# A change to a kernel

A Trainium2 kernel in raw Bass. Each change is traced through the code before it is run; then its result is given, and at the end why.

## The inputs

The reference program's inputs, by name, type and shape:

~~~text
x: float32 [100000, 16]
src: int32 [50000]
dst: int32 [50000]
edge_attr_2: float32 [50000, 2]
edge_attr_8: float32 [50000, 8]
edge_weight: float32 [50000]
node_vec1: float32 [100000, 1]
L0_gnn_weight: float32 [16]
L0_gnn_self_loop_weight: float32 []
L1_gnn_weight: float32 [4, 4, 16, 16]
L2_gnn_ln_g_n: float32 [16]
L2_gnn_ln_b_n: float32 [16]
L2_gnn_We_n: float32 [8, 128]
L2_gnn_be_n: float32 [128]
L2_gnn_Wr_n: float32 [16, 8]
L2_gnn_b_n: float32 [8]
L2_gnn_ln_g_r: float32 [16]
L2_gnn_ln_b_r: float32 [16]
L2_gnn_We_r: float32 [8, 128]
L2_gnn_be_r: float32 [128]
L2_gnn_Wr_r: float32 [16, 8]
L2_gnn_b_r: float32 [8]
L3_gnn_W_msg_tp: float32 [16, 8, 16]
L3_gnn_W_msg_lin: float32 [16, 16]
L3_gnn_W_upd_tp: float32 [16, 16, 16]
L3_gnn_W_upd_lin: float32 [16, 16]
~~~

## The kernel

This version passes the check below. Parts that the changes do not touch are left out, as marked.

~~~python
import concourse.bass as bass
from concourse import mybir
from contextlib import ExitStack
P = 128
N, E, D = 100000, 50000, 16
COLS = 784
NPAD = P * COLS
BC = 14
NB = COLS // BC
BW = BC * D
CH = 112
NCH = COLS // CH
CW = CH * D
PER = CH // BC
FULL = N // COLS
LAST = N - FULL * COLS
WIDE = FULL // 16 * 16
ET = E // P
REST = E - ET * P
EC = 392
VS, GS = 14, 28
NAT = ET + 1
T = 448
G = 8
GROUPS = T // G
RING = 4
ROUNDS = GROUPS // RING
FD, FS = 21, 13
D_EW, D_SRC, D_LO, D_HI, D_REV, D_FWD = 0, 1, 2, 3, 4, 12
S_FWD, S_UV, S_DST, S_LO, S_HI = 0, 8, 10, 11, 12
T2 = 8
A9 = T2 + 1
HALF = 8
ZW = 448
EPS = 1e-5
class Steps:
    def __init__(self, eng, sem):
        self.eng, self.sem, self.base, self.turn, self.per, self.k = eng, sem, 0, 0, 0, 0
    def begin(self, turn, per):
        self.turn, self.per, self.k = turn, per, 0
    def end(self, turns):
        assert self.k == self.per, (self.k, self.per)
        self.base += self.per * turns
        self.begin(0, 0)
    def close(self):
        self.base += self.k
        self.begin(0, 0)
    def did(self, instruction):
        self.k += 1
        instruction.then_inc(self.sem, 1)
    def settle(self):
        self.eng.wait_ge(self.sem, self.turn * self.per + (self.base + self.k))
def build_gnn(nc, x_in, src_in, dst_in, attr2_in, attr8_in, attr8_rev_in, ew_in, w0_in, slw_in, w1_in,
# ... lines 54 to 57 left out
    ALU, ACT, AX = mybir.AluOpType, mybir.ActivationFunctionType, mybir.AxisListType
    NORM_MSG = float((D * T2) ** -0.5)
    NORM_UPD = float((D * D) ** -0.5)
    NORM_LIN = float(D ** -0.5)
    ctx = ExitStack()
    with ctx:
        def sb(name, shape, dt=f32):
            return ctx.enter_context(nc.sbuf_tensor(name, shape, dt))
        def sem(name):
            return ctx.enter_context(nc.semaphore(name))
        table = nc.dram_tensor("table", (NPAD, D), f32)
        rec_by = [nc.dram_tensor("edges_by_dst", (P * T, FD), f32),
                  nc.dram_tensor("edges_by_src", (P * T, FS), f32)]
        scan = [nc.dram_tensor(f"scan{s}", (P, T * BW), f32) for s in range(2)]
        x = sb("x", [P, COLS * D])
        h = sb("h", [P, COLS * D])
        natD = sb("natD", [P, NAT * FD])
        natS = sb("natS", [P, NAT * FS])
        work = sb("work", [P, 9216])
        ident = sb("ident", [P, P])
# ... lines 78 to 85 left out
        keep = [sb(f"keep{s}", [P, T]) for s in range(2)]
# ... lines 87 to 105 left out
        at = 0
        def stage(words, dt=f32):
            nonlocal at
            at += words
            ap = x[:, at - words:at]
            return ap.bitcast(dt) if dt != f32 else ap
# ... lines 112 to 115 left out
        OH = h[:, 0:NB * EC // 2].bitcast(bf16).rearrange("p (j u) -> p j u", j=NB)
        JG = NB * GS
# ... lines 118 to 130 left out
        at_lo = [work[:, i * 1024:(i + 1) * 1024] for i in range(2)]
        spread = [work[:, 2048 + i * G * BW:2048 + (i + 1) * G * BW] for i in range(2)]
# ... lines 133 to 136 left out
        def late(words):
            nonlocal nat_at
            nat_at += words
            return natD[:, nat_at - words:nat_at]
# ... lines 141 to 144 left out
        Wfin = late(P)
# ... lines 146 to 148 left out
        prod = late(2048)
        rootT = late(4 * P)
        rootH = late(2 * P)
        W4 = W1
        uA, tA = prod[:, 0:CW], prod[:, 0:CW]
        assert nat_at <= NAT * FD, nat_at
        sq2 = natS[:, 0:CW]
        small2 = natS[:, 4096:4096 + 4 * CH]
        wide = [natS[:, i * 1024:(i + 1) * 1024] for i in range(4)]
        rt = work[:, 0:2 * CW]
        tC, tD = work[:, 2 * CW:3 * CW], work[:, 3 * CW:4 * CW]
        halves = [work[:, 4 * CW + i * 512:4 * CW + (i + 1) * 512] for i in range(4)]
        psK = ctx.enter_context(nc.psum_tensor("psK", [P, 2048], f32))
        psX = ctx.enter_context(nc.psum_tensor("psX", [P, 2048], f32))
        psT = psX[:, 0:512]
# ... lines 164 to 167 left out
        psQ = [psX[:, 0:1024], psX[:, 1024:2048]]
# ... lines 169 to 204 left out
        run_out = [sem(f"out{p}") for p in range(2)]
# ... lines 206 to 208 left out
                 ("floor", "center2", "square2", "varsum2"), ("scaled", "mixed", "varsum"),
                 ("scaled", "mixed", "relu", "floor", "center2", "square2", "varsum2")]
        nd = [{n: sem(f"n{l}_{n}") for n in nnames if n not in lacks[l]} for l in range(4)]
        unames = ("loadA", "filled", "emptied", "prod", "used", "half", "preact", "silu", "resid", "done")
        up = {n: sem(f"u_{n}") for n in unames}
        root_s = {n: sem(f"r_{n}") for n in ("rows", "rowsS", "sums", "added")}
        def v3(ap, f=D):
            return ap.rearrange("p (u f) -> p u f", f=f)
        def node_rows(t):
            return t.ap().rearrange("(p c) f -> p (c f)", p=P)
        def slots(s):
            return rec_by[s].ap().rearrange("(p t) f -> p (t f)", p=P)
        def at_chunk(t, c):
            return t[:, c * CW:(c + 1) * CW]
        FIELDS = [FD, FS]
        ORDER = [0, 1, 0, 1]
        LO, HI, ROW = [D_LO, S_LO], [D_HI, S_HI], [D_SRC, S_DST]
        def field(l, k, f, n=1):
            F = FIELDS[ORDER[l]]
            return v3(rec[k][:, 0:G * F], F)[:, :, f:f + n]
        GATHERED = 16 * G
        PAST_GATHERED = [l * ROUNDS * GATHERED for l in range(4)]
        PAST_REC = [l * ROUNDS * 16 for l in range(4)]
        PAST_OUT = [l * (GROUPS // 2) * 16 for l in range(4)]
        MASKS = 12
        CLEARED = 12
        IDS = 16 * 4
        ATTRS = 16 * 8
        SMALL = 16 * 2
        WEIGHTS = 16 * (2 + 8 * 13)
        LATE = 16 * 9
        NATIVE = 16 * NAT
        BLOCKS = [(0, 2), (2, 2), (4, 2), (6, 1)]
        QUADS = CH // 4
        DEEP = 4
        LAG = DEEP - 1
        PARTS = [(0, 4), (4, 3), (7, 4), (11, 3)]
        def bank_T(c, j):
            return 4 * c + j if c < 2 else 16 + 12 * (c - 2) + j
        def bank_S(c, j):
            return 8 + 12 * c + j if c < NCH - 1 else 4 + 12 * c + j
        def bank_U(c, j):
            return bank_S(c, j) + 4
        def products(q):
            return (wide[q % DEEP].rearrange("p (u k i) -> p u k i", k=D, i=D),
                    halves[q % DEEP].rearrange("p (u k i) -> p u k i", k=D, i=D // 2))
        block = ctx.enter_context(nc.Block())
        @block.sync
        def _(sp):
            def load(o, i, signal):
                sp.dma_start(o, i).then_inc(signal, 16)
            sp.wait_ge(cleared, CLEARED)
            with nc.allow_non_contiguous_dma(reason="the last column of edges and small weights"):
                for t, a in zip(ids, (dst_in, src_in)):
# ... lines 263 to 269 left out
                def empty(s):
                    sp.dma_start(slots(s).rearrange("p (k w) -> p k w", w=ZW),
                                 zeros[:, None, :].to_broadcast([P, FIELDS[s] * T // ZW, ZW]))\
                        .then_inc(zeroed[s], 16)
                empty(0)
                load(w0[:, :], w0_in[None, :].to_broadcast([P, D]), small_in)
                load(slw1[:, :], slw_in[None, :].to_broadcast([P, 1]), small_in)
                sp.wait_ge(unstaged, 1)
                sp.wait_ge(copied, 6)
                for a, b in ((0, WIDE), (WIDE, FULL)):
                    load(x[a:b, :], x_in[a * COLS:b * COLS, :].rearrange("(p c) f -> p (c f)", c=COLS), x_in_sem)
# ... lines 281 to 299 left out
                for l in range(4):
                    s, e = ORDER[l], ed[l]
                    F = FIELDS[s]
                    def fetch(k, g):
                        sp.dma_start(rec[k][:, 0:G * F], slots(s)[:, bass.ds(g * (G * F), G * F)])\
                            .then_inc(rec_in[k], 16)
                    def keep_run(k, g):
                        sp.wait_ge(e["run"], G * g + G)
                        sp.dma_start(scan[l % 2].ap()[:, bass.ds(g * (G * BW), G * BW)], acc[k % 2])\
                            .then_inc(run_out[k % 2], 16)
                    if l < 2:
                        sp.wait_ge(placed[l], NATIVE)
                    for k in range(RING):
                        fetch(k, k)
# ... lines 314 to 317 left out
                    def refill(k, g):
                        sp.wait_ge(e["spread"], g + 1)
                        sp.wait_ge(e["lo"], g + 1)
                        fetch(k, g + RING)
                    refill(0, 0)
# ... lines 323 to 331 left out
                    for p in range(2):
                        sp.wait_ge(run_out[p], PAST_OUT[l] + 16 * (GROUPS // 2))
                    for c in range(NCH):
                        if l < 3:
                            if c >= 2:
                                sp.wait_ge(nd[l + 1]["took" if l else "mixed"], c - 1)
                            to, signal = tin[c % 2], nd[l + 1][f"load{c % 2}"]
                        else:
                            if c >= 1:
                                sp.wait_ge(up["filled"], bank_T(c - 1, 3) + 1)
                            to, signal = tA, up["loadA"]
                        for j in range(0, PER):
                            t = sp.value_load(last[s][0:1, bass.ds(j + c * PER, 1)], min_val=0, max_val=T - 1)
                            sp.dma_start(to[:, bass.ds(j * BW, BW)], scan[l % 2].ap()[:, bass.ds(t * BW, BW)])\
                                .then_inc(signal, 16)
        @block.gpsimd
        def _(pool):
            pool.memset(ident[:, :], 0.0).then_inc(masks, 1)
            pool.memset(lower[:, :], 1.0).then_inc(masks, 1)
            pool.memset(rowmask[:, :], 1.0).then_inc(masks, 1)
            pool.memset(padmask[:, :], 1.0).then_inc(masks, 1)
            pool.memset(allones[:, :], 1.0).then_inc(masks, 1)
            pool.iota(iota1[:, :], pattern=[[1, P]], base=1, channel_multiplier=0,
                      allow_small_or_imprecise_dtypes=True).then_inc(masks, 1)
            pool.iota(iotaT, pattern=[[1, T]], base=0, channel_multiplier=0,
                      allow_small_or_imprecise_dtypes=True).then_inc(masks, 1)
            pool.wait_ge(masks, 4)
            pool.affine_select(out=ident[:, :], in_=ident[:, :], compare_op=ALU.not_equal, fill=1.0, base=0,
# ... lines 360 to 369 left out
            def place(s):
                F, nat = FIELDS[s], (natD, natS)[s]
                pool.wait_ge(zeroed[s], 16)
                pool.wait_ge(copied, 6)
                for v in range(VS):
                    pool.wait_ge(places[s], v + 1)
                    for u in range(v * GS, min(v * GS + GS, NAT)):
                        n = REST if u == ET else P
                        pool.indirect_dma_start(
                            out=rec_by[s].ap(), out_offset=bass.IndirectOffsetOnAxis(ap=pos[s][0:n, u:u + 1], axis=0),
                            in_=nat[0:n, u * F:(u + 1) * F], in_offset=None).then_inc(placed[s], 16)
# ... lines 381 to 385 left out
                def gather(k, i, first=False):
                    pool.wait_ge(rec_in[k], i * 16 + (PAST_REC[l] + 16))
                    if not first:
                        pool.wait_ge(used, i * RING + (k - RING + 1))
                    for u in range(G):
                        pool.indirect_dma_start(
                            out=rows[k][:, u * D:(u + 1) * D], out_offset=None, in_=table.ap(),
                            in_offset=bass.IndirectOffsetOnAxis(
                                ap=rec[k][:, u * F + f:u * F + f + 1].bitcast(i32), axis=0))\
                            .then_inc(gath[k], 16)
# ... lines 396 to 403 left out
            def finish(c):
                xs = x[:, bass.ds(c * CW, CW)]
                pool.wait_ge(up["emptied"], bank_U(c, 3) + 1)
                pool.wait_ge(up["resid"], c + 1)
                nc.gpsimd.tensor_tensor(xs, xs, tC, ALU.add).then_inc(up["done"], 1)
            def update(c, first):
                xs = x[:, bass.ds(c * CW, CW)]
                for q in range(QUADS):
                    if q == 17 and not first:
                        finish(c - 1)
                    if q == 21:
                        nc.gpsimd.tensor_tensor(xs, xs, h[:, bass.ds(c * CW, CW)], ALU.add).then_inc(up["resid"], 1)
                    w, hf = products(q)
                    pool.wait_ge(up["used"], c * QUADS + (q + 1))
                    nc.gpsimd.tensor_tensor(hf, w[:, :, :, 0:8], w[:, :, :, 8:16], ALU.add).then_inc(up["half"], 1)
# ... lines 419 to 422 left out
        def _(pe):
            pe.wait_ge(masks, MASKS)
            def count(s):
# ... lines 426 to 428 left out
                for w, ps in ((allones, psX), (lower, psK)):
# ... lines 430 to 434 left out
                    k.then_inc(counted, 1)
                pe.wait_ge(places[s], VS)
                nc.tensor.transpose(psK[:, 0:P], first128, ident[:, :]).then_inc(firstT, 1)
                pe.wait_ge(hits, s + 1)
                nc.tensor.matmul(psK[:, 512:512 + T], onesf, hitT, start=True, stop=True).then_inc(firstT, 1)
            count(0)
            count(1)
            pe.wait_ge(kept, 2)
            def spin(n):
                for _ in range(n):
                    nc.tensor.matmul(psT[:, 256:512], ident[:, :], keep[0][:, 0:256], start=True, stop=True)
            for l in range(4):
                e = ed[l]
                if l == 1:
                    pe.wait_ge(expanded, 1)
                if l == 1:
                    parts = [(0, 32 * m, 32, W1[:, m * 512:(m + 1) * 512]) for m in range(4)]
# ... lines 452 to 458 left out
                def sums_of(q, tiles):
                    par = q % 2
                    for t in tiles:
                        o = t // 2 * 512 + t % 2 * BW
                        nc.tensor.matmul(psK[:, o:o + BW], at_lo[par][:, t * P:(t + 1) * P],
                                         spread[par][:, t * BW:(t + 1) * BW], start=True, stop=True)\
                            .then_inc(e["summed"], 1)
                def sums(i, k, half, first=False):
                    q = i * RING + (k - 1)
                    if half == 0:
                        pe.wait_ge(e["spread"], q + 1)
                        pe.wait_ge(e["lo"], q + 1)
                    if not first:
                        pe.wait_ge(e["run"], q * G + (4 * half + 4 - G))
                    sums_of(q, range(4 * half, 4 * half + 4))
                def late_product(g, m):
                    s, row, high, w = parts[m]
                    if g == 1:
                        pe.wait_ge(e["used"], m + 1)
                    elif g > 1:
                        pe.wait_ge(e["run"], (g - 2) * G + 2 * (m - 1))
                    nc.tensor.matmul(psK[:, (m - 2) * 512:(m - 2) * 512 + w.shape[1]],
                                     featT[row:row + high, s * P:(s + 1) * P], w[row:row + high, :],
                                     start=True, stop=True).then_inc(e["prod"], 1)
                def upper_sums(g):
                    pe.wait_ge(e["spread"], g)
                    pe.wait_ge(e["lo"], g)
                    if g > 1:
                        pe.wait_ge(e["run"], (g - 1) * G)
                    sums_of(g - 1, range(4, 8))
                def lower_sums(g):
                    for b in range(2):
                        pe.wait_ge(e["used"], g * n + 3 + b)
                        sums_of(g - 1, (2 * b, 2 * b + 1))
                def product(i, k, m, first):
                    g = i * RING + k
                    s, row, high, w = parts[m]
                    if not first:
                        pe.wait_ge(e["used"], (g - 1) * n + (m + 1))
                    nc.tensor.matmul(psP[m % 2][:, 0:w.shape[1]], featT[row:row + high, s * P:(s + 1) * P],
                                     w[row:row + high, :],
                                     start=True, stop=True).then_inc(e["prod"], 1)
                def root_rows(i, k):
                    pe.wait_ge(root_s["rows"], i * RING + (k + 1))
                    for b in range(BLOCKS[k][1]):
                        nc.tensor.transpose(psT[:, 256 + b * P:256 + (b + 1) * P], rootH[:, b * P:(b + 1) * P],
                                            ident[:, :])
                def root_products(i, k, first):
                    g = i * RING + k
                    pe.wait_ge(root_s["rowsS"], g + 1)
                    if not first:
                        pe.wait_ge(root_s["added"], g)
                    for b in range(BLOCKS[k][1]):
                        for s in range(2):
                            kk = nc.tensor.matmul(psR[:, b * P:(b + 1) * P],
                                                  rootT[:, (2 * s + b) * P:(2 * s + b + 1) * P],
                                                  Wroot[s], start=s == 0, stop=s == 1)
                    kk.then_inc(root_s["sums"], 1)
# ... lines 517 to 550 left out
                if l == 1:
                    pe.wait_ge(late_in, LATE)
                    nc.tensor.matmul(psR[:, 0:256], mlinT[0:D, :], upd[0:D, :], start=True, stop=True)\
                        .then_inc(w4_psum, 1)
                    pe.wait_ge(w4_ready, 1)
            def next_bank(n):
                if n >= 4:
                    pe.wait_ge(up["emptied"], n - 3)
                return (n % 4) * 512
            def sum_rows(c, j):
                pe.wait_ge(up["loadA"], c * (16 * PER) + 16 * PER)
                o = next_bank(bank_T(c, j))
                b0, nb = PARTS[j]
                for b in range(nb):
                    k = nc.tensor.transpose(psK[:, o + b * P:o + (b + 1) * P], tA[:, (b0 + b) * P:(b0 + b + 1) * P],
                                            ident[:, :])
                k.then_inc(up["filled"], 1)
            def silu_rows(c, j):
                pe.wait_ge(up["silu"], 2 * c + (1 + j // 2))
                o = next_bank(bank_S(c, j))
                b0, nb = PARTS[j]
                for b in range(nb):
                    k = nc.tensor.transpose(psK[:, o + b * P:o + (b + 1) * P], tC[:, (b0 + b) * P:(b0 + b + 1) * P],
                                            ident[:, :])
                k.then_inc(up["filled"], 1)
            def step_update(c, j):
                o = next_bank(bank_U(c, j))
                b0, nb = PARTS[j]
                for b in range(nb):
                    k = nc.tensor.matmul(psK[:, o + b * P:o + (b + 1) * P],
                                         rt[:, CW + (b0 + b) * P:CW + (b0 + b + 1) * P], Wfin, start=True, stop=True)
                k.then_inc(up["filled"], 1)
            def step(c, first, last_one):
                for q in range(QUADS):
                    if not first:
                        if q in (1, 2, 6, 7):
                            silu_rows(c - 1, (1, 2, 6, 7).index(q))
                        if q in (9, 10, 12, 13):
                            step_update(c - 1, (9, 10, 12, 13).index(q))
                    if not last_one and q in (16, 18, 20, 22):
                        sum_rows(c + 1, (16, 18, 20, 22).index(q))
                    if q in (0, 8, 14, 22):
                        pe.wait_ge(up["emptied"], bank_T(c, (0, 8, 14, 22).index(q)) + 1)
                    if not first or q >= 2:
                        pe.wait_ge(up["used"], c * QUADS + (q - 1))
                    for j in range(2):
                        b, m = q // 2, 2 * (q % 2) + j
                        two = slice(32 * m, 32 * m + 32)
                        k = nc.tensor.matmul(psQ[q % 2][:, j * 512:(j + 1) * 512], rt[two, b * P:(b + 1) * P],
                                             W4[two, m * 512:(m + 1) * 512], start=True, stop=True)
                    k.then_inc(up["prod"], 1)
            for j in range(4):
                sum_rows(0, j)
            step(0, True, False)
            for c in range(1, NCH - 1):
                step(c, False, False)
            step(NCH - 1, False, True)
            for j in range(4):
                silu_rows(NCH - 1, j)
            for j in range(4):
                step_update(NCH - 1, j)
        @block.scalar
        def _(act):
            S = nc.scalar
            act.wait_ge(attrs_in, ATTRS)
            nd_, ns_ = v3(natD[:, :], FD), v3(natS[:, :], FS)
            S.activation(nd_[:, :, D_REV:D_REV + T2], v3(r8_s, T2)[:, 0:NAT, :], ACT.Copy).then_inc(copied, 1)
# ... lines 618 to 623 left out
            def square(n, c, which=""):
                act.wait_ge(n["center" + which], c + 1)
                S.activation(sq2 if which else sq[c % 2], at_chunk(h, c), ACT.Square).then_inc(n["square" + which], 1)
            def root(n, c):
                act.wait_ge(n["varsum"], c + 1)
                S.activation(sdevs[c % 2], var, ACT.Sqrt, bias=eps[:, :], scale=1.0 / D).then_inc(n["sdev"], 1)
            def store(n, c):
                act.wait_ge(n["norm"], c + 1)
                act.dma_start(at_chunk(node_rows(table), c), at_chunk(h, c)).then_inc(n["store"], 16)
            def nodes(l):
                n = nd[l]
                def scaled(c):
                    if c:
                        act.wait_ge(n["took"], c)
                    S.activation(mixb, at_chunk(h, c), ACT.Copy, scale=slw1[:, :]).then_inc(n["scaled"], 1)
                def relu(c):
                    act.wait_ge(n["mixed"], c + 1)
                    S.activation(mixb, mixb, ACT.Relu).then_inc(n["relu"], 1)
                if l == 2:
                    def root2(c):
                        act.wait_ge(n["varsum2"], c + 1)
                        S.activation(sdev2, total2, ACT.Sqrt).then_inc(n["sdev"], 1)
# ... lines 646 to 672 left out
            def edges(l):
                e = ed[l]
                def hat_factors(i, k):
                    hv = hats[k % 2][:, :].rearrange("p (u c n) -> p u c n", c=2, n=4)
                    for m in range(4):
                        a = S.activation(hv[:, :, :, m], field(l, k, S_UV, 2), ACT.Abs, scale=1.5,
                                         bias=hatb[:, m:m + 1])
                    a.then_inc(e["hatsraw"], 1)
                    act.wait_ge(e["hatsraw"], i * RING + (k + 1))
                    S.activation(hats[k % 2][:, :], hats[k % 2][:, :], ACT.Relu, scale=-1.0, bias=one[:, :])\
                        .then_inc(e["hats"], 1)
                def partition_of(i, k, started):
                    par = k % 2
                    if started:
                        act.wait_ge(e["summed"], i * (RING * G) + (k - 1) * G)
                    for t in range(G):
                        a = S.activation(at_lo[par][:, t * P:(t + 1) * P], iota1[:, :], ACT.Abs,
                                         bias=field(l, k, LO[ORDER[l]])[:, t, :])
                    a.then_inc(e["abs"], 1)
                    act.wait_ge(e["abs"], i * RING + (k + 1))
                    S.activation(at_lo[par], at_lo[par], ACT.Relu, scale=-1.0, bias=one[:, :]).then_inc(e["lo"], 1)
                def root_rows(i, k):
                    o, nb = BLOCKS[k]
                    S.activation(rootH[:, 0:nb * P], h[:, bass.ds(i * (7 * P) + o * P, nb * P)], ACT.Copy)\
                        .then_inc(root_s["rows"], 1)
                def features(i, k):
                    act.wait_ge(e["bandT"], i * RING + (k + 1))
                    ps = psT[:, (k % 2) * P:(k % 2 + 1) * P]
                    if l == 2:
                        for s in range(2):
                            a = S.activation(featT[:, s * P:(s + 1) * P], ps, ACT.Relu,
                                             scale=gains[s][:, :], bias=shifts[s][:, :])
                    else:
                        a = S.activation(featT[:, 0:P], ps, ACT.Copy)
                    a.then_inc(e["bandS"], 1)
                    if l == 2:
                        w = BLOCKS[k][1] * P
                        for s in range(2):
                            a = S.activation(rootT[:, 2 * s * P:2 * s * P + w], psT[:, 256:256 + w], ACT.Relu,
                                             scale=gains[s][:, :], bias=shifts[s][:, :])
                        a.then_inc(root_s["rowsS"], 1)
                        if k + 1 < RING:
                            root_rows(i, k + 1)
                def group(i, k, started=True):
                    if l == 2 and k == 0:
                        root_rows(i, k)
                    if l:
                        features(i, k)
                    act.wait_ge(rec_in[k], i * 16 + (PAST_REC[l] + 16))
                    if l == 1:
                        hat_factors(i, k)
                    partition_of(i, k, started)
                    if l == 3:
                        act.wait_ge(e["preact"], i * RING + (k + 1))
                        S.activation(raw[k % 2], basis, ACT.Silu, scale=NORM_MSG).then_inc(e["silu"], 1)
                for k in range(RING):
                    group(0, k, k >= 2)
                for i in range(1, ROUNDS):
                    for k in range(RING):
                        group(i, k)
            def expand():
                act.wait_ge(weights, WEIGHTS)
                for v in range(8):
                    m = rowmask[:, v:v + 1]
# ... lines 737 to 754 left out
            HW = CW // 2
            def emptied(n, out, j, scale=1.0):
                act.wait_ge(up["filled"], n + 1)
                b0, nb = PARTS[j]
                o = (n % 4) * 512
                return S.activation(out[:, b0 * P:(b0 + nb) * P], psK[:, o:o + nb * P], ACT.Copy, scale=scale)\
                    .then_inc(up["emptied"], 1)
            def copy_sums(c, j):
                if c:
                    act.wait_ge(up["prod"], (c - 1) * QUADS + (j // 2 + 1) * (QUADS // 2))
                emptied(bank_T(c, j), rt[:, 0:CW], j)
            def silu(c, half):
                act.wait_ge(up["preact"], 2 * c + (half + 1))
                S.activation(tC[:, half * HW:(half + 1) * HW], tD[:, half * HW:(half + 1) * HW], ACT.Silu,
                             scale=NORM_UPD).then_inc(up["silu"], 1)
            def move(c, j):
                emptied(bank_S(c, j), rt[:, CW:2 * CW], j)
            def take_update(c, j):
                emptied(bank_U(c, j), tC, j, NORM_LIN)
            def store_out(c):
                for a, b in ((0, WIDE), (WIDE, FULL)):
                    act.dma_start(out[a * COLS:b * COLS, :].rearrange("(p c) f -> p (c f)", c=COLS)
                                  [:, bass.ds(c * CW, CW)], x[a:b, bass.ds(c * CW, CW)]).then_inc(stored, 16)
            def step(c, first, last_one):
                if not first:
                    move(c - 1, 0)
                    move(c - 1, 1)
                    silu(c - 1, 1)
                    move(c - 1, 2)
                    move(c - 1, 3)
                    for j in range(4):
                        take_update(c - 1, j)
                if not last_one:
                    copy_sums(c + 1, 0)
                    copy_sums(c + 1, 1)
                if not first:
                    act.wait_ge(up["done"], c)
                silu(c, 0)
                if not first:
                    store_out(c - 1)
                if not last_one:
                    copy_sums(c + 1, 2)
                    copy_sums(c + 1, 3)
            for j in range(4):
                copy_sums(0, j)
            step(0, True, False)
            for c in range(1, NCH - 1):
                step(c, False, False)
            step(NCH - 1, False, True)
            move(NCH - 1, 0)
            move(NCH - 1, 1)
            silu(NCH - 1, 1)
            move(NCH - 1, 2)
            move(NCH - 1, 3)
            act.wait_ge(up["done"], NCH)
            store_out(NCH - 1)
            act.dma_start(out[FULL * COLS:N, :].rearrange("(p c) f -> p (c f)", p=1),
                          x[FULL:FULL + 1, 0:LAST * D]).then_inc(stored, 16)
            act.wait_ge(stored, 16 * (2 * NCH + 1))
        @block.vector
        def _(dve):
            V = nc.vector
            own = Steps(dve, dve_step)
            def clear(t, value=0.0):
                V.memset(t, value).then_inc(cleared, 1)
# ... lines 820 to 835 left out
            def bc(ap, f=D):
                return ap[:, :, None].to_broadcast([P, ap.shape[1], f])
# ... lines 838 to 859 left out
            def sort(s):
# ... lines 861 to 865 left out
                A, B, C, I = tiny
# ... lines 867 to 869 left out
                def b4(t):
                    return t.rearrange("p (b j) -> p b j", b=4)
# ... lines 872 to 923 left out
            def load_wait(n, c):
                dve.wait_ge(n[f"load{c % 2}"], 16 * PER * (c // 2 + 1))
            def mean_of(t, m):
                own.did(V.tensor_reduce(m, v3(t), AX.X, ALU.add))
            def center(t, m, c, done):
                V.scalar_tensor_tensor(v3(at_chunk(h, c)), bc(m), -1.0 / D, v3(t), ALU.mult, ALU.add).then_inc(done, 1)
# ... lines 930 to 933 left out
                def mix(c):
                    load_wait(n, c)
                    dve.wait_ge(n["scaled"], c + 1)
                    V.tensor_tensor(mixb, mixb, tin[c % 2], ALU.add).then_inc(n["mixed"], 1)
# ... lines 938 to 966 left out
            def nodes_twice(n):
                for c in range(NCH + 2):
# ... lines 969 to 995 left out
                    if c >= 2:
# ... lines 997 to 999 left out
                        own.settle()
                        V.tensor_tensor(v3(hs), v3(hs), bc(sdev2), ALU.mult).then_inc(n["norm"], 1)
                own.close()
            STEPS = [2, 3, 3, 1]
            def edges(l):
                s, e = ORDER[l], ed[l]
                def columns(i, k):
                    dve.wait_ge(rec_in[k], i * 16 + (PAST_REC[l] + 16))
                    own.did(V.tensor_tensor(v3(at_hi[k % 2][:, :], BC), iota14[:, None, :].to_broadcast([P, G, BC]),
                                            field(l, k, HI[s]).to_broadcast([P, G, BC]), ALU.is_equal))
                def spread_out(k):
                    par = k % 2
                    V.tensor_tensor(spread[par].rearrange("p (u c f) -> p u c f", c=BC, f=D),
                                    v3(at_hi[par][:, :], BC)[:, :, :, None].to_broadcast([P, G, BC, D]),
                                    v3(raw[par])[:, :, None, :].to_broadcast([P, G, BC, D]), ALU.mult)\
                        .then_inc(e["spread"], 1)
                def run(i, k, first=False, second=False):
                    q = i * RING + (k - 1)
                    par = (k - 1) % 2
                    for t in range(G):
                        if l in (1, 2):
                            if t == 0:
                                dve.wait_ge(e["summed"], q * G + G)
                        elif t % 4 == 0:
                            dve.wait_ge(e["summed"], q * G + (t + 4))
                        if t == 0 and not first and not second:
                            dve.wait_ge(run_out[par], i * 32 + (PAST_OUT[l] + 16 * ((k - 1) // 2)))
                        if t or not first:
                            dve.wait_ge(e["run"], q * G + t)
                        o = t // 2 * 512 + t % 2 * BW
                        was = acc[par][:, (t - 1) * BW:t * BW] if t else acc[1 - par][:, (G - 1) * BW:G * BW]
                        V.scalar_tensor_tensor(acc[par][:, t * BW:(t + 1) * BW], was,
                                               keep[s][:, bass.ds(q * G + t, 1)], psK[:, o:o + BW],
                                               ALU.mult, ALU.add).then_inc(e["run"], 1)
                def messages(i, k):
                    g = i * RING + k
                    par = k % 2
                    if l == 0:
                        dve.wait_ge(gath[k], i * GATHERED + (PAST_GATHERED[l] + GATHERED))
                        V.tensor_tensor(v3(raw[par]), v3(rows[k][:, :]),
                                        field(l, k, D_EW).to_broadcast([P, G, D]), ALU.mult).then_inc(e["taken"], 1)
                        columns(i, k)
                        dve.wait_ge(e["taken"], g + 1)
                        own.did(V.tensor_tensor(v3(raw[par]), v3(raw[par]),
                                                w0[:, None, :].to_broadcast([P, G, D]), ALU.mult))
                    elif l == 1:
# ... lines 1046 to 1052 left out
                        for m in range(4):
                            dve.wait_ge(e["prod"], g * 4 + (m + 1))
                            V.tensor_tensor(prod[:, m * 512:(m + 1) * 512].rearrange("p (u o k) -> p u o k", o=D, k=D),
                                            product_at[m].rearrange("p (u o k) -> p u o k", o=D, k=D),
# ... lines 1057 to 1102 left out
                def root(i, k):
                    o, nb = BLOCKS[k]
                    w = nb * P
                    xs = x[:, bass.ds(i * (7 * P) + o * P, w)]
                    g1 = i * RING + (k + 1)
                    dve.wait_ge(root_s["sums"], g1)
                    V.tensor_tensor(xs, xs, psR[:, 0:w], ALU.add).then_inc(root_s["added"], 1)
                    dve.wait_ge(root_s["added"], g1)
                    V.tensor_tensor(v3(xs), v3(xs), bias16[:, None, :].to_broadcast([P, nb * 8, D]), ALU.add)
# ... lines 1112 to 1135 left out
            for l in range(4):
# ... lines 1137 to 1144 left out
                        k = V.tensor_scalar(W4[:, v * 256:(v + 1) * 256].rearrange("p (k i) -> p i k", k=D),
                                            v3(psR[:, 0:256]), rowmask[:, v:v + 1], NORM_LIN, ALU.mult, ALU.mult)
                    k.then_inc(w4_ready, 1)
                edges(l)
            def halved(c, q):
                dve.wait_ge(up["half"], c * QUADS + (q + 1))
                k = V.tensor_reduce(v3(tD[:, 64 * q:64 * q + 64]), products(q)[1], AX.X, ALU.add)
                if (q + 1) % (QUADS // 2) == 0:
                    k.then_inc(up["preact"], 1)
            def update(c, first):
                for q in range(QUADS):
                    dve.wait_ge(up["prod"], c * QUADS + (q + 1))
                    V.tensor_tensor(products(q)[0], psQ[q % 2].rearrange("p (u k i) -> p u k i", k=D, i=D),
                                    v3(h[:, bass.ds(c * CW + 64 * q, 64)])[:, :, None, :].to_broadcast([P, 4, D, D]),
                                    ALU.mult).then_inc(up["used"], 1)
                    if q >= LAG:
                        if q == LAG and not first:
                            dve.wait_ge(up["silu"], 2 * c - 1)
                        if q == LAG + QUADS // 2 and not first:
                            dve.wait_ge(up["silu"], 2 * c)
                        halved(c, q - LAG)
                    elif not first:
# ... lines 1167 to 1170 left out
            for q in range(QUADS - LAG, QUADS):
                halved(NCH - 1, q)
            dve.wait_ge(up["resid"], NCH)
            for j, (b0, nb) in enumerate(PARTS):
                n = bank_U(NCH - 1, j)
                dve.wait_ge(up["filled"], n + 1)
                xs = x[:, (NCH - 1) * CW + b0 * P:(NCH - 1) * CW + (b0 + nb) * P]
                o = (n % 4) * 512
                k = V.scalar_tensor_tensor(xs, psK[:, o:o + nb * P], NORM_LIN, xs, ALU.mult, ALU.add)
            k.then_inc(up["done"], 1)
_INS = ["x", "src", "dst", "edge_attr_2", "edge_attr_8", "edge_attr_8_reversed", "edge_weight", "L0_gnn_weight",
# ... lines 1182 to 1185 left out
def kernel(**inputs):
# ... lines 1187 to 1193 left out
    for name in _INS:
# ... lines 1195 to 1197 left out
        args.append(nc.dram_tensor(f"in_{name}_dram", a.shape, _mybir.dt.from_np(a.dtype), kind="ExternalInput").ap())
    out = nc.dram_tensor("out_0_dram", (N, D), _mybir.dt.float32, kind="ExternalOutput").ap()
# ... lines 1200 to 1203 left out
~~~

## The check

Each version is built for the chip and then run in the instruction-level simulator with its race detector on. The run must end, and the outputs must be finite and agree with the reference within bounds. A version can fail by a data race, a semaphore race, a deadlock, NaN or inf, wrong values, a read of memory that it has not written, or a refusal by the build. The simulator fills memory that was never written with NaN and refuses most reads of bytes that still belong to an earlier tile.

## Change 1, to the kernel above

~~~diff
--- before.py
+++ after.py
@@ -8,6 +8,7 @@
 BC = 14
 NB = COLS // BC
 BW = BC * D
+HB = BW // 2
 CH = 112
 NCH = COLS // CH
 CW = CH * D
@@ -69,6 +70,7 @@
         rec_by = [nc.dram_tensor("edges_by_dst", (P * T, FD), f32),
                   nc.dram_tensor("edges_by_src", (P * T, FS), f32)]
         scan = [nc.dram_tensor(f"scan{s}", (P, T * BW), f32) for s in range(2)]
+        scan_by_column = nc.dram_tensor("scan_by_column", (HB, T * 2 * P), f32)
         x = sb("x", [P, COLS * D])
         h = sb("h", [P, COLS * D])
         natD = sb("natD", [P, NAT * FD])
@@ -150,14 +152,16 @@
         rootT = late(4 * P)
         rootH = late(2 * P)
         W4 = W1
-        uA, tA = prod[:, 0:CW], prod[:, 0:CW]
+        uA = prod[:, 0:CW]
         assert nat_at <= NAT * FD, nat_at
         sq2 = natS[:, 0:CW]
         small2 = natS[:, 4096:4096 + 4 * CH]
         wide = [natS[:, i * 1024:(i + 1) * 1024] for i in range(4)]
-        rt = work[:, 0:2 * CW]
-        tC, tD = work[:, 2 * CW:3 * CW], work[:, 3 * CW:4 * CW]
-        halves = [work[:, 4 * CW + i * 512:4 * CW + (i + 1) * 512] for i in range(4)]
+        sums_in = [work[0:HB, i * 2048:(i + 1) * 2048] for i in range(2)]
+        siluT, tC = work[:, 4096:4096 + CW], work[:, 4096 + CW:4096 + 2 * CW]
+        tD = natD[:, 2048:2048 + CW]
+        halves = [prod[:, i * 512:(i + 1) * 512] for i in range(4)]
+        acc_by_column = [natS[0:HB, i * 2048:(i + 1) * 2048] for i in range(2)]
         psK = ctx.enter_context(nc.psum_tensor("psK", [P, 2048], f32))
         psX = ctx.enter_context(nc.psum_tensor("psX", [P, 2048], f32))
         psT = psX[:, 0:512]
@@ -209,7 +213,7 @@
                  ("floor", "center2", "square2", "varsum2"), ("scaled", "mixed", "varsum"),
                  ("scaled", "mixed", "relu", "floor", "center2", "square2", "varsum2")]
         nd = [{n: sem(f"n{l}_{n}") for n in nnames if n not in lacks[l]} for l in range(4)]
-        unames = ("loadA", "filled", "emptied", "prod", "used", "half", "preact", "silu", "resid", "done")
+        unames = ("load0", "load1", "filled", "emptied", "prod", "used", "half", "preact", "silu", "resid", "done")
         up = {n: sem(f"u_{n}") for n in unames}
         root_s = {n: sem(f"r_{n}") for n in ("rows", "rowsS", "sums", "added")}
         def v3(ap, f=D):
@@ -243,12 +247,10 @@
         DEEP = 4
         LAG = DEEP - 1
         PARTS = [(0, 4), (4, 3), (7, 4), (11, 3)]
-        def bank_T(c, j):
-            return 4 * c + j if c < 2 else 16 + 12 * (c - 2) + j
         def bank_S(c, j):
-            return 8 + 12 * c + j if c < NCH - 1 else 4 + 12 * c + j
+            return 8 * c + j
         def bank_U(c, j):
-            return bank_S(c, j) + 4
+            return 8 * c + 4 + j
         def products(q):
             return (wide[q % DEEP].rearrange("p (u k i) -> p u k i", k=D, i=D),
                     halves[q % DEEP].rearrange("p (u k i) -> p u k i", k=D, i=D // 2))
@@ -305,6 +307,10 @@
                             .then_inc(rec_in[k], 16)
                     def keep_run(k, g):
                         sp.wait_ge(e["run"], G * g + G)
+                        if l == 3:
+                            sp.dma_start(scan_by_column.ap()[:, g * 2048:(g + 1) * 2048], acc_by_column[k % 2])\
+                                .then_inc(run_out[k % 2], 16)
+                            return
                         sp.dma_start(scan[l % 2].ap()[:, bass.ds(g * (G * BW), G * BW)], acc[k % 2])\
                             .then_inc(run_out[k % 2], 16)
                     if l < 2:
@@ -337,12 +343,13 @@
                                 sp.wait_ge(nd[l + 1]["took" if l else "mixed"], c - 1)
                             to, signal = tin[c % 2], nd[l + 1][f"load{c % 2}"]
                         else:
-                            if c >= 1:
-                                sp.wait_ge(up["filled"], bank_T(c - 1, 3) + 1)
-                            to, signal = tA, up["loadA"]
+                            if c >= 2:
+                                sp.wait_ge(up["prod"], (c - 1) * QUADS)
+                            to, signal = sums_in[c % 2], up[f"load{c % 2}"]
+                        whole, w = (scan[l % 2], BW) if l < 3 else (scan_by_column, 2 * P)
                         for j in range(0, PER):
                             t = sp.value_load(last[s][0:1, bass.ds(j + c * PER, 1)], min_val=0, max_val=T - 1)
-                            sp.dma_start(to[:, bass.ds(j * BW, BW)], scan[l % 2].ap()[:, bass.ds(t * BW, BW)])\
+                            sp.dma_start(to[:, bass.ds(j * w, w)], whole.ap()[:, bass.ds(t * w, w)])\
                                 .then_inc(signal, 16)
         @block.gpsimd
         def _(pool):
@@ -459,6 +466,14 @@
                 def sums_of(q, tiles):
                     par = q % 2
                     for t in tiles:
+                        if l == 3:
+                            for half in range(2):
+                                o = t * 2 * P + half * P
+                                k = nc.tensor.matmul(psK[0:HB, o:o + P],
+                                                     spread[par][:, t * BW + half * HB:t * BW + (half + 1) * HB],
+                                                     at_lo[par][:, t * P:(t + 1) * P], start=True, stop=True)
+                            k.then_inc(e["summed"], 1)
+                            continue
                         o = t // 2 * 512 + t % 2 * BW
                         nc.tensor.matmul(psK[:, o:o + BW], at_lo[par][:, t * P:(t + 1) * P],
                                          spread[par][:, t * BW:(t + 1) * BW], start=True, stop=True)\
@@ -557,14 +572,6 @@
                 if n >= 4:
                     pe.wait_ge(up["emptied"], n - 3)
                 return (n % 4) * 512
-            def sum_rows(c, j):
-                pe.wait_ge(up["loadA"], c * (16 * PER) + 16 * PER)
-                o = next_bank(bank_T(c, j))
-                b0, nb = PARTS[j]
-                for b in range(nb):
-                    k = nc.tensor.transpose(psK[:, o + b * P:o + (b + 1) * P], tA[:, (b0 + b) * P:(b0 + b + 1) * P],
-                                            ident[:, :])
-                k.then_inc(up["filled"], 1)
             def silu_rows(c, j):
                 pe.wait_ge(up["silu"], 2 * c + (1 + j // 2))
                 o = next_bank(bank_S(c, j))
@@ -578,33 +585,30 @@
                 b0, nb = PARTS[j]
                 for b in range(nb):
                     k = nc.tensor.matmul(psK[:, o + b * P:o + (b + 1) * P],
-                                         rt[:, CW + (b0 + b) * P:CW + (b0 + b + 1) * P], Wfin, start=True, stop=True)
+                                         siluT[:, (b0 + b) * P:(b0 + b + 1) * P], Wfin, start=True, stop=True)
                 k.then_inc(up["filled"], 1)
-            def step(c, first, last_one):
+            def step(c, first):
                 for q in range(QUADS):
                     if not first:
                         if q in (1, 2, 6, 7):
                             silu_rows(c - 1, (1, 2, 6, 7).index(q))
                         if q in (9, 10, 12, 13):
                             step_update(c - 1, (9, 10, 12, 13).index(q))
-                    if not last_one and q in (16, 18, 20, 22):
-                        sum_rows(c + 1, (16, 18, 20, 22).index(q))
-                    if q in (0, 8, 14, 22):
-                        pe.wait_ge(up["emptied"], bank_T(c, (0, 8, 14, 22).index(q)) + 1)
+                    if q == 0:
+                        pe.wait_ge(up[f"load{c % 2}"], (c // 2 + 1) * (16 * PER))
                     if not first or q >= 2:
                         pe.wait_ge(up["used"], c * QUADS + (q - 1))
-                    for j in range(2):
-                        b, m = q // 2, 2 * (q % 2) + j
-                        two = slice(32 * m, 32 * m + 32)
-                        k = nc.tensor.matmul(psQ[q % 2][:, j * 512:(j + 1) * 512], rt[two, b * P:(b + 1) * P],
-                                             W4[two, m * 512:(m + 1) * 512], start=True, stop=True)
+                    for at in range(2):
+                        n = 4 * q + 2 * at
+                        for m, wide_by in ((n, 2),) if n // 7 == (n + 1) // 7 else ((n, 1), (n + 1, 1)):
+                            o = at * 512 + (m - n) * 256
+                            k = nc.tensor.matmul(psQ[q % 2][:, o:o + wide_by * 256],
+                                                 sums_in[c % 2][:, m // 7 * P:(m // 7 + 1) * P],
+                                                 W4[0:HB, m % 7 * 256:(m % 7 + wide_by) * 256], start=True, stop=True)
                     k.then_inc(up["prod"], 1)
-            for j in range(4):
-                sum_rows(0, j)
-            step(0, True, False)
-            for c in range(1, NCH - 1):
-                step(c, False, False)
-            step(NCH - 1, False, True)
+            step(0, True)
+            for c in range(1, NCH):
+                step(c, False)
             for j in range(4):
                 silu_rows(NCH - 1, j)
             for j in range(4):
@@ -759,23 +763,19 @@
                 o = (n % 4) * 512
                 return S.activation(out[:, b0 * P:(b0 + nb) * P], psK[:, o:o + nb * P], ACT.Copy, scale=scale)\
                     .then_inc(up["emptied"], 1)
-            def copy_sums(c, j):
-                if c:
-                    act.wait_ge(up["prod"], (c - 1) * QUADS + (j // 2 + 1) * (QUADS // 2))
-                emptied(bank_T(c, j), rt[:, 0:CW], j)
             def silu(c, half):
                 act.wait_ge(up["preact"], 2 * c + (half + 1))
                 S.activation(tC[:, half * HW:(half + 1) * HW], tD[:, half * HW:(half + 1) * HW], ACT.Silu,
                              scale=NORM_UPD).then_inc(up["silu"], 1)
             def move(c, j):
-                emptied(bank_S(c, j), rt[:, CW:2 * CW], j)
+                emptied(bank_S(c, j), siluT, j)
             def take_update(c, j):
                 emptied(bank_U(c, j), tC, j, NORM_LIN)
             def store_out(c):
                 for a, b in ((0, WIDE), (WIDE, FULL)):
                     act.dma_start(out[a * COLS:b * COLS, :].rearrange("(p c) f -> p (c f)", c=COLS)
                                   [:, bass.ds(c * CW, CW)], x[a:b, bass.ds(c * CW, CW)]).then_inc(stored, 16)
-            def step(c, first, last_one):
+            def step(c, first):
                 if not first:
                     move(c - 1, 0)
                     move(c - 1, 1)
@@ -784,23 +784,14 @@
                     move(c - 1, 3)
                     for j in range(4):
                         take_update(c - 1, j)
-                if not last_one:
-                    copy_sums(c + 1, 0)
-                    copy_sums(c + 1, 1)
                 if not first:
                     act.wait_ge(up["done"], c)
                 silu(c, 0)
                 if not first:
                     store_out(c - 1)
-                if not last_one:
-                    copy_sums(c + 1, 2)
-                    copy_sums(c + 1, 3)
-            for j in range(4):
-                copy_sums(0, j)
-            step(0, True, False)
-            for c in range(1, NCH - 1):
-                step(c, False, False)
-            step(NCH - 1, False, True)
+            step(0, True)
+            for c in range(1, NCH):
+                step(c, False)
             move(NCH - 1, 0)
             move(NCH - 1, 1)
             silu(NCH - 1, 1)
@@ -1026,6 +1017,15 @@
                             dve.wait_ge(run_out[par], i * 32 + (PAST_OUT[l] + 16 * ((k - 1) // 2)))
                         if t or not first:
                             dve.wait_ge(e["run"], q * G + t)
+                        if l == 3:
+                            w = 2 * P
+                            of = acc_by_column
+                            was = of[par][:, (t - 1) * w:t * w] if t else of[1 - par][:, (G - 1) * w:G * w]
+                            V.scalar_tensor_tensor(of[par][:, t * w:(t + 1) * w], was,
+                                                   keep[s][0:HB, q * G + t:q * G + t + 1],
+                                                   psK[0:HB, t * w:(t + 1) * w], ALU.mult, ALU.add)\
+                                .then_inc(e["run"], 1)
+                            continue
                         o = t // 2 * 512 + t % 2 * BW
                         was = acc[par][:, (t - 1) * BW:t * BW] if t else acc[1 - par][:, (G - 1) * BW:G * BW]
                         V.scalar_tensor_tensor(acc[par][:, t * BW:(t + 1) * BW], was,
@@ -1145,6 +1145,10 @@
                         k = V.tensor_scalar(W4[:, v * 256:(v + 1) * 256].rearrange("p (k i) -> p i k", k=D),
                                             v3(psR[:, 0:256]), rowmask[:, v:v + 1], NORM_LIN, ALU.mult, ALU.mult)
                     k.then_inc(w4_ready, 1)
+                if l == 3:
+                    own.did(V.memset(acc_by_column[1], 0.0))
+                    own.settle()
+                    own.close()
                 edges(l)
             def halved(c, q):
                 dve.wait_ge(up["half"], c * QUADS + (q + 1))
~~~

### Trace

1. Hunks in order.
 - `HB = BW // 2` = 112.
 - New DRAM `scan_by_column` (112, 448*256).
 - Aliases: `tA` and `rt` go. `sums_in` = work[0:112, 0:4096], `siluT` = work 4096:5888, `tC` = work 5888:7680, `tD` = natD 2048:3840, `halves` = prod 0:2048, `acc_by_column` = natS[0:112, 0:4096].
 - Semaphores: `loadA` becomes `load0`/`load1`.
 - Banks: `bank_T` goes; `bank_S` = 8c+j, `bank_U` = 8c+4+j.
 - SP: `keep_run` for l == 3, and the final loads.
 - PE: transposed sums for l == 3, `sum_rows` gone, new product loop.
 - ACT: `copy_sums` gone.
 - DVE: the l == 3 branch in `run`, and a memset before `edges(3)`.

2. Does the transposed sum have legal shapes? lhsT is `spread[par][:, t * BW + half * HB:...]`, [128,112]; rhs is `at_lo` [128,128]; out is `psK[0:HB, o:o+P]`, [112,128]. For t=0, o = 0 and 128; for t=3, 768 and 896; for t=7, 1792 and 1920, ending at 2048. No output crosses a 512-word bank, and tile t stays in bank t//2 as before. Every matmul is a complete group with start and stop, so a cleared written-bit costs nothing: by the Trainium skill's PSUM page a start clears bits, not data.

3. Are the counts of `summed` kept? There is one increment per tile, on the second matmul; matmuls complete in program order (TensorE page), so it covers both. `sums` waits `run` >= q*8 + 4*half - 4. For q=1, half 0 it waits for 4, so tiles 0-3 are consumed and banks 0,1 are free while DVE reads banks 2,3. For half 1 it waits for 8. There is no bank conflict.

4. Is `keep[s][0:HB, ...]` valid when partitions now mean column and feature? The factor must be equal on all partitions. The visible source is `matmul(psK[:, 512:512 + T], onesf, hitT)`, a ones product that gives every output row the same sum, and `last[s][0:1, ...]` also treats the run boundary as one number per block. The write of `keep` itself is in the left-out part of sort; the printed lines support uniformity.

5. First run of l=3: q=0, par=0, t=0 reads `acc_by_column[1][:, 1792:2048]`. `V.memset(acc_by_column[1], 0.0)` writes it, and `own.did`, `own.settle()` give the completion wait the VectorE page requires; `own.close()` adds 1 to base with per=0. No NaN from there. At t=1 it waits `run` >= 1. At q=1, t=0 it reads buffer 0 at 1792:2048 after `run` >= 8. The operands are one SBUF tensor, one pointer scalar and one PSUM tensor, all starting at partition 0: legal.

6. Reuse of `acc_by_column` against the outgoing DMA. q=2 (i=0,k=3) waits run_out[0] >= PAST_OUT+16, the store of q=0. q=3 (i=1,k=0) waits run_out[1] >= 32-16 = 16, the store of q=1. q=55 waits in the same pattern. `keep_run` waits `run` >= 8g+8, all eight tiles. Stores cover g=0..55, 56*2048 = 114688 = 448*256 words per row, so every t in 0..447 is written.

7. Who else holds natS? Placement DMAs read it, but SP waits `placed[1]` before l=1 fetches. `sq2` and presumably the small temporaries belong to `nodes_twice`, before l=3 edges; `small2` starts at 4096, outside. `wide` covers the same bytes in the last phase: the first `products(0)` write waits `prod` >= 1, whose matmul waits load0 >= 128, whose DMAs follow SP's wait for both full `run_out`. That chain closes the last stores' reads.

8. Work: `sums_in` overlays `at_lo` and `spread`. SP starts loading only after all stores, hence after all `run`, hence after all `summed`; the PE reads of both are complete. `siluT` and `tC` overlay the rest of `spread` and the old acc area, which the l=3 edges no longer write; ACT's first write waits `preact`, later still.

9. Load counts: each chunk brings 8 DMAs, 128. PE waits (c//2+1)*128: c=0 load0>=128, c=1 load1>=128, c=2 load0>=256, c=6 load0>=512. Can two chunks mix on one semaphore? For c=2 SP waits `prod` >= 28, all chunk 0 matmuls, which themselves waited for load0>=128. c=6 waits for 140, chunk 4 done. The buffer and the semaphore are both free, so the DMA page's warning about two transfers sharing a count is met: the wait always needs every increment issued so far.

10. Does the product pick the right node? Block j of a chunk is 256 wide: half 0 holds columns 0-6, half 1 columns 7-13, so node m lies at block m//7 and rows (m%7)*16. q=0: n=0 wide 2, then n=2 wide 2. q=1: n=4 wide 2; n=6 splits: m=6 takes block 0, W4 1536:1792, o=512; m=7 takes block 1, W4 0:256, o=768. q=27: n=108 wide 2 (block 15, W4 768:1280), n=110 (110%7=5) W4 1280:1792. The last block index is 111//7 = 15, ending at 2048 columns. Outputs are 512 wide at most, inside one bank.

11. With 112 rows contracted instead of 32, W4 must be zero off the node's rows. `W4[:, v * 256:...]` is written over all partitions as psR times `rowmask[:, v:v+1]`. The old 32-row use held nodes 2m and 2m+1 at columns m*512, so the mask must select 16 rows 16v..16v+15 even there. For v=0..6 rows outside are zero over the full height. The mask's select is partly left out. `mlinT[0:D,:]` gives all 128 rows, so row repetition is as before. out = sums.T @ W4 puts node lo on partitions, matching `h`.

12. Bank counters now: PE fills S(c,0..3) then U(c,0..3), n = 8c..8c+7; ACT empties in the same order: move 0, 1, silu, move 2, 3, take_update 0..3. U(c,j) waits `emptied` >= 8c+j+1, exactly move(c,j), so `siluT` part j is written and the bank free. S(c,0), c>=1, waits 8c-3: U(c-1,0) emptied. For c=0 the first use of psK has no `emptied` wait, but `silu` >= 1 follows the whole edge phase. At the end, U(6,0) n=52 waits 49; move(6,0) is the 49th. DVE reads U(6,j) at `filled` >= 53+j.

13. Could `siluT` be overwritten early? move(c,0) waits `filled` >= 8c+1, after step_update(c-1,3) in PE order. `tC`: take_update follows all S transposes; silu(c,0) waits `done` >= c, finish(c-1) having read it. Closed.

14. Deadlock: PE q=6 in step c waits `silu` >= 2c, needing halved(c-1,27). That is in left-out DVE lines for q<LAG, needing `prod` for q=0..2 and Pool's `half` >= 28c. DVE q=17 waits `silu` >= 2c; pool's finish at q=17 waits `emptied` >= 8c, from PE q=13. Nothing cycles, and removing the T banks only removes waits.

15. `halves` in prod: pool writes half q after `used` q+1, which DVE issues after halved(q-4), so rotation holds. `prod` is free of `tA`. `tD` at natD 2048:3840: the `late` order before `Wfin` is left out. If W1 is at 0:2048, this falls on the next weights, finished before the update; an overlap with `Wfin` or W1 would give wrong values, and cannot be shown from the printed lines.

16. Weighing: no fault is found. The riskiest new access is `W4[0:HB, ...]` against rows of seven nodes, closed by the `rowmask` factor in the W4 write; next the natS accumulator, closed by the memset and the `run_out` waits. The residual risk is the hidden placement of `tD`. The forecast is a pass.

Verdict before the run: it passes the check (chance of passing: 84 in 100).

### Result

The version passed the check.

## Why change 1 passed

A near version failed with a semaphore race:

~~~text
SemaphoreRace: PE (I-19952) waits for semaphore $213 u_loadA >= 128, which can be met by SP (I-3668) (incremented it to 16), SP (I-3682) (incremented it to 32), SP (I-3696) (incremented it to 48), SP (I-3710) (incremented it to 64), SP (I-3724) (incremented it to 80), SP (I-3738) (incremented it to 96), SP (I-3752) (incremented it to 112), SP (I-3766) (incremented it to 128) and also by SP (I-3696) (incremented it to 48), SP (I-3710) (incremented it to 64), SP (I-3724) (incremented it to 80), SP (I-3738) (incremented it to 96), SP (I-3752) (incremented it to 112), SP (I-3766) (incremented it to 128), SP (I-3780) (incremented it to 144), SP (I-3794) (incremented it to 160): on hardware the wa [cut]
~~~

From that version to this one:

~~~diff
--- before.py
+++ after.py
@@ -214,5 +214,5 @@
                  ("scaled", "mixed", "relu", "floor", "center2", "square2", "varsum2")]
         nd = [{n: sem(f"n{l}_{n}") for n in nnames if n not in lacks[l]} for l in range(4)]
-        unames = ("loadA", "filled", "emptied", "prod", "used", "half", "preact", "silu", "resid", "done")
+        unames = ("load0", "load1", "filled", "emptied", "prod", "used", "half", "preact", "silu", "resid", "done")
         up = {n: sem(f"u_{n}") for n in unames}
         root_s = {n: sem(f"r_{n}") for n in ("rows", "rowsS", "sums", "added")}
@@ -346,5 +346,5 @@
                             if c >= 2:
                                 sp.wait_ge(up["prod"], (c - 1) * QUADS)
-                            to, signal = sums_in[c % 2], up["loadA"]
+                            to, signal = sums_in[c % 2], up[f"load{c % 2}"]
                         whole, w = (scan[l % 2], BW) if l < 3 else (scan_by_column, 2 * P)
                         for j in range(0, PER):
@@ -596,5 +596,5 @@
                             step_update(c - 1, (9, 10, 12, 13).index(q))
                     if q == 0:
-                        pe.wait_ge(up["loadA"], c * (16 * PER) + 16 * PER)
+                        pe.wait_ge(up[f"load{c % 2}"], (c // 2 + 1) * (16 * PER))
                     if not first or q >= 2:
                         pe.wait_ge(up["used"], c * QUADS + (q - 1))
~~~

The place most easily broken is the chunk load. The change gives `sums_in` two buffers and lets SP issue chunks 0 and 1 with no wait between them, since the first wait inside the chunk loop stands under `if c >= 2:`. Sixteen DMAs can then be in flight before PE has consumed anything.

The near version counted both chunks on `loadA`. Its message shows the result: PE's wait for 128 can be met by I-3668 to I-3766, or without I-3668 and I-3682 by I-3696 to I-3766 plus I-3780 and I-3794, which belong to chunk 1. PE could read chunk 0 before it has landed. The Trainium skill's DMA page gives the same rule: DMAs in flight that share a semaphore can fill each other's count, so each in-flight slot needs its own.

The passing version sends chunk c to `up[f"load{c % 2}"]`, and PE waits `(c // 2 + 1) * (16 * PER)`: 128, 128, 256, up to 512 for c=6. Chunk 2 reuses load0 only after `prod` >= 28, and those matmuls follow the wait for load0 >= 128. Every wait therefore needs all increments issued on its semaphore.

The kernel before the change kept a single `loadA` safely, because SP waited for `filled` of `bank_T(c - 1, 3)`, so only one chunk was in flight.

On a chip. No chip run of this version is shown, and a pass in the simulator leaves that open.

The trace in hindsight. The forecast was right. Step 9 decided it: it asked whether two chunks can mix on one semaphore and closed that with 28, 140 and the waits for 128, 256 and 512, all of which recount correctly.

Step 14 is false in "removing the T banks only removes waits". It also retargets one: `silu_rows(c, j)` for c >= 1 now waits `emptied` >= 8c+j-3, the release of U(c-1,j), where the old numbering (c from 1 to 5) made it wait for T(c+1,j). The new target comes earlier in ACT's order, so this wait is only loosened and the step's finding of no cycle stands. Step 14 also leaves out SP's new `prod` wait.

Left-out lines also carried parts of the trace, among them `keep` (step 4), the old acc area (step 8), the mask (step 11), early DVE lines (step 14) and the place of `tD` (step 15). The pass settles these for the simulator only.

To carry over. When a load stream goes from one buffer to two, check how many DMAs can be in flight before the first consumer wait, and, where the consumer waits for one buffer's loads and not for all that can be in flight, that buffers whose loads can be in flight together, with no order between them, count on separate semaphores, each reused only after the wait on its earlier count has passed or after the increments which that wait counted.
